# A change to a kernel

A Trainium2 kernel in raw Bass for eight cores. Each change is traced through the code before it is run; then its result is given, and at the end why.

## The inputs

From the reference program:

~~~python
kernel_name = 'mk_recurrent_d1_jaxref_r8_26de62'
~~~

The reference program's inputs, by name, type and shape, before any split over the cores:

~~~text
L0_attn_hidden_states: float32 [2, 1024, 512]
L0_attn_up_w: float32 [128, 512]
L0_attn_gate_w: float32 [128, 512]
L0_attn_local_point: float32 [128]
L0_attn_local_approx_output: float32 [512, 128]
L0_attn_fuse_weight: float32 [512, 128, 6]
L0_attn_discount_factor: float32 [6]
L0_attn_ffn_gate_w: float32 [1248, 512]
L0_attn_ffn_up_w: float32 [1248, 512]
L0_attn_ffn_down_w: float32 [512, 1248]
L0_ffn_gate_t: int32 [1792, 512]
L0_ffn_up_t: int32 [1792, 512]
L0_ffn_down_t: int32 [512, 1792]
L0_ffn_gate_s: float32 [1792]
L0_ffn_up_s: float32 [1792]
L0_ffn_down_s: float32 [512]
~~~

## The kernel

This version passes the check below.

~~~python
import math
from contextlib import ExitStack
import concourse.bass as bass
from concourse import mybir
P = 128
F32 = mybir.dt.float32
F32R = mybir.dt.float32r
F16 = mybir.dt.float16
I32 = mybir.dt.int32
ALU = mybir.AluOpType
ACT = mybir.ActivationFunctionType
CORES = 8
ALL_ROWS = 2048
ROWS = ALL_ROWS // CORES
RT = ROWS // P
H = 512
KT = H // P
S = 128
G = 6
FA, FB = 1792, 1248
JA = FA // P
JB = (FB + P - 1) // P
CW = KT * P
CHUNK = 3 * CW
GATE, UP, DOWN = PARTS = tuple(slice(i * CW, (i + 1) * CW) for i in range(3))
ORDER = "BBABABAABAABABAABAABAAAB"
UNITS = len(ORDER)
NTH = [ORDER[:u].count(ORDER[u]) for u in range(UNITS)]
UNIT_A = [u for u in range(UNITS) if ORDER[u] == "A"]
UNIT_B = [u for u in range(UNITS) if ORDER[u] == "B"]
assert len(UNIT_A) == JA and len(UNIT_B) == JB
RAW = 6
INTS = 4
WD = 4
WB = 4
HB = 3
WARM = 20
SPLIT = 2
TERM_AFTER = {u: n // 2 for n, u in enumerate(UNIT_A) if n % 2 == 0}
FUSE_AFTER = {u: n // 2 for n, u in enumerate(UNIT_A) if n % 2 == 1}
XS = 2.0 ** 11
HALF = H // 2
EPS = 1e-5
KEEP = 2.5
RESULTS = ((0, slice(0, H)), (1, slice(0, HALF)), (1, slice(HALF, H)))
GSC, USC, LP, DISC = 0, JA, 2 * JA, 2 * JA + 1
VEC = 2 * JA + 1 + G
def build(nc, x, wA, wB, wlocal, wfuse, vec, dscale, out):
    with ExitStack() as ctx:
        def sb(name, shape, dt):
            return ctx.enter_context(nc.sbuf_tensor(name, shape, dt))
        def psum(name):
            return ctx.enter_context(nc.psum_tensor(name, [P, 512], F32))
        def sem(name):
            return ctx.enter_context(nc.semaphore(name))
        xrow = sb("xrow", [P, RT, H], F32)
        xn = sb("xn", [P, RT, H], F32)
        res = xn
        xhi = sb("xhi", [P, KT, ROWS], F32R)
        xlo = sb("xlo", [P, KT, ROWS], F32R)
        xhi16 = sb("xhi16", [P, KT, ROWS], F16)
        xlo16 = sb("xlo16", [P, KT, ROWS], F16)
        bn = sb("bn", [P, RT, 6], F32)
        mv = sb("mv", [P, RT, 2], F32)
        negm = sb("negm", [P, 1], F32)
        rstd = sb("rstd", [P, RT], F32)
        eps = sb("eps", [P, 1], F32)
        unused = sb("unused", [P, 2], F32)
        ident = sb("ident", [P, P], F32)
        idle = sb("idle", [P, ROWS], F16)
        raw = sb("raw", [P, RAW, CHUNK], F32)
        wint = sb("wint", [P, INTS, 2 * CW], F16)
        wdown = sb("wdown", [P, WD, CW], F32R)
        whi = sb("whi", [P, WB, CHUNK], F32R)
        wlo = sb("wlo", [P, WB, CHUNK], F32R)
        lraw = sb("lraw", [P, 2 * CW], F32)
        lhi = sb("lhi", [P, 2 * CW], F32R)
        llo = sb("llo", [P, 2 * CW], F32R)
        fraw = sb("fraw", [P, G + 1, H], F32)
        fhi = sb("fhi", [P, G + 1, H], F32R)
        flo = sb("flo", [P, G + 1, H], F32R)
        vecs = sb("vecs", [P, VEC], F32)
        em = sb("em", [P, G], F32)
        euler = sb("euler", [P, G], F32)
        minus = sb("minus", [P, G], F32)
        dsb = sb("dsb", [P, H], F32)
        sg = sb("sg", [P, 2, ROWS], F32)
        h32 = sb("h32", [P, 2, ROWS], F32)
        hhi = sb("hhi", [P, HB, ROWS], F32R)
        hlo = sb("hlo", [P, HB, ROWS], F32R)
        up = sb("up", [P, 2, ROWS], F32)
        delta = sb("delta", [P, ROWS], F32)
        near = sb("near", [P, ROWS], F32)
        thi = sb("thi", [P, G + 1, ROWS], F32R)
        tlo = sb("tlo", [P, G + 1, ROWS], F32R)
        g = lraw[:, :].rearrange("p (i h) -> p i h", i=RT)
        late = sb("late", [P, HALF], F32)
        pair = [(psum(f"gate{i}"), psum(f"up{i}")) for i in range(2)]
        acc_a = [psum(f"acc_a{i}") for i in range(RT)]
        acc_b = [psum(f"acc_b{i}") for i in range(RT)]
        last_bank = pair[1][0]
        s_x = [sem(f"s_x{i}") for i in range(RT)]
        s_vec = sem("s_vec")
        s_ds = sem("s_ds")
        s_local = [sem(f"s_local{i}") for i in range(2)]
        s_fuse = [sem(f"s_fuse{m}") for m in range(G + 1)]
        s_part = [[sem(f"s_part{u}_{p}") for p in range(3)] for u in range(SPLIT)]
        s_raw = [sem(f"s_raw{i}") for i in range(RAW)]
        s_out = [sem(f"s_out{i}") for i in range(RT + 1)]
        s_eps = sem("s_eps")
        s_idle = sem("s_idle")
        s_xhi16 = sem("s_xhi16")
        s_xlo16 = sem("s_xlo16")
        s_scales = sem("s_scales")
        s_zero = sem("s_zero")
        s_id = sem("s_id")
        s_bn = sem("s_bn")
        s_ag = sem("s_ag")
        s_sd = sem("s_sd")
        s_neg = sem("s_neg")
        s_rs = sem("s_rs")
        s_xn = [sem(f"s_xn{i}") for i in range(RT)]
        s_T = sem("s_T")
        s_xhi = sem("s_xhi")
        s_xlo = sem("s_xlo")
        s_lhi = sem("s_lhi")
        s_llo = sem("s_llo")
        s_em = sem("s_em")
        s_pow = sem("s_pow")
        s_fhi = sem("s_fhi")
        s_flo = sem("s_flo")
        s_int = sem("s_int")
        s_wdown = sem("s_wdown")
        s_whi = sem("s_whi")
        s_wlo = sem("s_wlo")
        s_gate = sem("s_gate")
        s_up = sem("s_up")
        s_silu = sem("s_silu")
        s_free = sem("s_free")
        s_hhi = sem("s_hhi")
        s_hlo = sem("s_hlo")
        s_down = sem("s_down")
        s_dve = sem("s_dve")
        s_term = sem("s_term")
        s_ascaled = sem("s_ascaled")
        s_g = sem("s_g")
        s_s = sem("s_s")
        s_res = sem("s_res")
        block = ctx.enter_context(nc.Block())
        def banks(u):
            return pair[(u + 1) % 2]
        def landed(u, part):
            if u < SPLIT:
                return s_part[u][part], 16
            return s_raw[u % RAW], 16 * (u // RAW + (u % RAW >= SPLIT))
        def turned(i):
            return acc_b[i][:, :].rearrange("p (k r) -> p k r", k=KT)
        @block.sync
        def _(sp):
            def source(u):
                n = NTH[u]
                return (wA if ORDER[u] == "A" else wB)[:, n * CHUNK:(n + 1) * CHUNK]
            def target(u):
                to = raw[:, u % RAW, :]
                return to.bitcast(I32) if ORDER[u] == "A" else to
            for i in range(RT):
                sp.dma_start(xrow[:, i, :], x[i * P:(i + 1) * P, :]).then_inc(s_x[i], 16)
            for n in range(2):
                part = slice((1 - n) * CW, (2 - n) * CW)
                sp.dma_start(lraw[:, part], wlocal[:, part]).then_inc(s_local[n], 16)
            for u in range(SPLIT):
                for p, part in enumerate(PARTS):
                    sp.dma_start(target(u)[:, part], source(u)[:, part]).then_inc(s_part[u][p], 16)
            for u in range(SPLIT, UNITS):
                before = u - RAW
                if before >= 0:
                    if ORDER[before] == "A":
                        sp.wait_ge(s_int, NTH[before] + 1)
                        sp.wait_ge(s_wdown, NTH[before] + 1)
                    else:
                        sp.wait_ge(s_wlo, 3 * NTH[before] + 3)
                sp.dma_start(target(u), source(u)).then_inc(s_raw[u % RAW], 16)
                if u in FUSE_AFTER:
                    m = FUSE_AFTER[u]
                    sp.dma_start(fraw[:, m, :], wfuse[:, m * H:(m + 1) * H]).then_inc(s_fuse[m], 16)
            sp.dma_start(dsb[:, :], dscale).then_inc(s_ds, 16)
            for n, (i, cols) in enumerate(RESULTS):
                sp.wait_ge(s_res, n + 1)
                sp.dma_start(out[i * P:(i + 1) * P, cols], res[:, i, cols]).then_inc(s_out[n], 16)
            for n in range(len(RESULTS)):
                sp.wait_ge(s_out[n], 16)
        @block.gpsimd
        def _(pool):
            pool.memset(ident[:, :], 0.0).then_inc(s_zero, 1)
            pool.wait_ge(s_zero, 1)
            pool.affine_select(out=ident[:, :], in_=ident[:, :], compare_op=ALU.not_equal, fill=1.0, base=0,
                               pattern=[[-1, P]], channel_multiplier=1).then_inc(s_id, 1)
            pool.memset(euler[:, :], math.e).then_inc(s_pow, 1)
            pool.wait_ge(s_neg, 1)
            pool.wait_ge(s_rs, 1)
            pool.tensor_scalar(xn[:, 0, :], xrow[:, 0, :], negm[:, 0:1], rstd[:, 0:1], ALU.add, ALU.mult)\
                .then_inc(s_xn[0], 1)
            for n in range(2):
                part = slice((1 - n) * CW, (2 - n) * CW)
                pool.wait_ge(s_local[n], 16)
                pool.tensor_scalar(lhi[:, part], lraw[:, part], 1.0, 1.0, ALU.mult, ALU.mult).then_inc(s_lhi, 1)
            pool.wait_ge(s_vec, 16)
            pool.tensor_scalar(minus[:, :], vecs[:, DISC:DISC + G], -1.0, 1.0, ALU.mult, ALU.mult).then_inc(s_pow, 1)
            pool.wait_ge(s_pow, 2)
            pool.tensor_tensor(minus[:, 1:G], minus[:, 1:G], vecs[:, DISC:DISC + G - 1], ALU.add).then_inc(s_pow, 1)
            pool.wait_ge(s_pow, 3)
            pool.tensor_tensor(em[:, :], euler[:, :], minus[:, :], ALU.pow).then_inc(s_em, 1)
        @block.scalar
        def _(act):
            def integers_down(u):
                a = NTH[u]
                act.wait_ge(*landed(u, 2))
                if a >= WD:
                    act.wait_ge(s_down, UNIT_A[a - WD] + 1)
                act.activation(wdown[:, a % WD, :], raw[:, u % RAW, DOWN].bitcast(I32), ACT.Copy).then_inc(s_wdown, 1)
            def weights_high(u, p):
                b = NTH[u]
                act.wait_ge(*landed(u, p))
                if b >= WB and p == 0:
                    act.wait_ge(s_down, UNIT_B[b - WB] + 1)
                act.activation(whi[:, b % WB, PARTS[p]], raw[:, u % RAW, PARTS[p]], ACT.Copy).then_inc(s_whi, 1)
            def fuse_high(m):
                act.wait_ge(s_fuse[m], 16)
                act.activation(fhi[:, m, :], fraw[:, m, :], ACT.Copy).then_inc(s_fhi, 1)
            act.dma_start(vecs[:, :], vec).then_inc(s_vec, 16)
            act.wait_ge(s_eps, 1)
            act.activation(unused[:, 0:1], eps[:, :], ACT.Sqrt)
            for i in range(RT):
                act.wait_ge(s_ag, i + 1)
                act.activation(rstd[:, i:i + 1], mv[:, i, 1:2], ACT.Sqrt, bias=eps[:, 0:1]).then_inc(s_sd, 1)
                if i == 0:
                    act.activation(negm[:, :], mv[:, 0, 0:1], ACT.Copy, scale=-1.0).then_inc(s_neg, 1)
            for i in range(RT):
                act.wait_ge(s_T, i + 1)
                act.activation(xhi[:, :, i * P:(i + 1) * P], turned(i), ACT.Copy).then_inc(s_xhi, 1)
            act.activation(unused[:, 1:2], eps[:, :], ACT.Silu)
            weights_high(0, 0)
            weights_high(0, 1)
            for i in range(RT):
                act.wait_ge(s_xlo, i + 1)
                act.activation(xhi16[:, :, i * P:(i + 1) * P], turned(i), ACT.Copy, scale=XS).then_inc(s_xhi16, 1)
            weights_high(0, 2)
            for p in range(3):
                weights_high(1, p)
            act.wait_ge(s_scales, 2)
            for u in range(UNITS):
                coming = ORDER[u + 2] if u + 2 < UNITS else None
                act.wait_ge(s_gate, u + 2)
                act.activation(sg[:, u % 2, :], banks(u)[0][:, 0:ROWS], ACT.Silu,
                               scale=vecs[:, GSC + NTH[u]:GSC + NTH[u] + 1] if ORDER[u] == "A" else 1.0).then_inc(s_silu, 1)
                if coming == "B":
                    weights_high(u + 2, 0)
                act.wait_ge(s_free, u + 2)
                if u >= HB:
                    act.wait_ge(s_down, u - HB + 1)
                act.activation(hhi[:, u % HB, :], h32[:, u % 2, :], ACT.Copy).then_inc(s_hhi, 1)
                if coming == "A":
                    integers_down(u + 2)
                if coming == "B":
                    weights_high(u + 2, 1)
                    weights_high(u + 2, 2)
                if u in FUSE_AFTER:
                    fuse_high(FUSE_AFTER[u])
            for i in range(RT):
                act.wait_ge(s_ascaled, i + 1)
                act.activation(g[:, i, :], g[:, i, :], ACT.Silu).then_inc(s_g, 1)
        @block.vector
        def _(dve):
            steps = [0]
            def link(ins):
                steps[0] += 1
                ins.then_inc(s_dve, 1)
                dve.wait_ge(s_dve, steps[0])
            def stats(i):
                dve.wait_ge(s_x[i], 16)
                dve.bn_stats(bn[:, i, :], xrow[:, i, :]).then_inc(s_bn, 1)
            def aggregate(i):
                dve.wait_ge(s_bn, i + 1)
                dve.bn_aggr(mv[:, i, :], bn[:, i, :]).then_inc(s_ag, 1)
            def inverse(i):
                dve.wait_ge(s_sd, i + 1)
                dve.reciprocal(rstd[:, i:i + 1], rstd[:, i:i + 1]).then_inc(s_rs, 1)
            def local_low(n):
                part = slice((1 - n) * CW, (2 - n) * CW)
                dve.wait_ge(s_lhi, n + 1)
                dve.tensor_tensor(llo[:, part], lraw[:, part], lhi[:, part].bitcast(F32), ALU.subtract).then_inc(s_llo, 1)
            def weights_low(u, p):
                b, part = NTH[u], PARTS[p]
                if b >= WB and p == 0:
                    dve.wait_ge(s_down, UNIT_B[b - WB] + 1)
                dve.wait_ge(s_whi, 3 * b + p + 1)
                dve.tensor_tensor(wlo[:, b % WB, part], raw[:, u % RAW, part], whi[:, b % WB, part].bitcast(F32),
                                  ALU.subtract).then_inc(s_wlo, 1)
            def integers(u):
                a = NTH[u]
                dve.wait_ge(*landed(u, 1))
                if a >= INTS:
                    dve.wait_ge(s_up, UNIT_A[a - INTS] + 2)
                dve.tensor_scalar(wint[:, a % INTS, :], raw[:, u % RAW, 0:2 * CW].bitcast(I32), 1.0, None, ALU.mult)\
                    .then_inc(s_int, 1)
            def fuse_low(m):
                dve.wait_ge(s_fhi, m + 1)
                dve.tensor_tensor(flo[:, m, :], fraw[:, m, :], fhi[:, m, :].bitcast(F32), ALU.subtract).then_inc(s_flo, 1)
            def local_out():
                distance, projection = banks(-1)
                dve.wait_ge(s_gate, 1)
                dve.tensor_scalar(delta[:, :], distance[:, 0:ROWS], vecs[:, LP:LP + 1], None, ALU.subtract).then_inc(s_dve, 1)
                dve.wait_ge(s_up, 1)
                dve.tensor_scalar(up[:, 0, :], projection[:, 0:ROWS], 1.0, None, ALU.mult).then_inc(s_free, 1)
                steps[0] += 1
                dve.wait_ge(s_dve, steps[0])
                link(dve.scalar_tensor_tensor(out=near[:, :], in0=delta[:, :], scalar=KEEP, in1=delta[:, :],
                                              op0=ALU.is_le, op1=ALU.mult))
                link(dve.scalar_tensor_tensor(out=near[:, :], in0=delta[:, :], scalar=-KEEP, in1=near[:, :],
                                              op0=ALU.is_ge, op1=ALU.mult))
                dve.wait_ge(s_free, 1)
            def term(m):
                old, new = up[:, (m + 1) % 2, :], up[:, m % 2, :]
                if m:
                    if m == 1:
                        dve.wait_ge(s_em, 1)
                    link(dve.scalar_tensor_tensor(out=new, in0=old, scalar=em[:, m - 1:m], in1=(near if m == 5 else delta)[:, :],
                                                  op0=ALU.mult, op1=ALU.mult))
                link(dve.tensor_scalar(thi[:, m, :], new, 1.0, None, ALU.mult))
                dve.tensor_tensor(tlo[:, m, :], new, thi[:, m, :].bitcast(F32), ALU.subtract).then_inc(s_term, 1)
            dve.memset(idle[:, :], 0.0).then_inc(s_idle, 1)
            dve.memset(eps[:, :], EPS).then_inc(s_eps, 1)
            stats(0)
            aggregate(0)
            stats(1)
            inverse(0)
            aggregate(1)
            inverse(1)
            dve.wait_ge(s_rs, 2)
            dve.tensor_scalar(xn[:, 1, :], xrow[:, 1, :], mv[:, 1, 0:1], rstd[:, 1:2], ALU.subtract, ALU.mult)\
                .then_inc(s_xn[1], 1)
            for i in range(RT):
                rows = slice(i * P, (i + 1) * P)
                dve.wait_ge(s_xhi, i + 1)
                dve.tensor_tensor(xlo[:, :, rows], turned(i), xhi[:, :, rows].bitcast(F32), ALU.subtract).then_inc(s_xlo, 1)
            local_low(0)
            local_low(1)
            weights_low(0, 0)
            weights_low(0, 1)
            dve.wait_ge(s_vec, 16)
            for scales in (slice(GSC, GSC + JA), slice(USC, USC + JA)):
                dve.tensor_scalar(vecs[:, scales], vecs[:, scales], 1.0 / XS, None, ALU.mult).then_inc(s_scales, 1)
            local_out()
            for i in range(RT):
                rows = slice(i * P, (i + 1) * P)
                dve.wait_ge(s_xhi16, i + 1)
                dve.scalar_tensor_tensor(out=xlo16[:, :, rows], in0=turned(i), scalar=XS, in1=xhi16[:, :, rows],
                                         op0=ALU.mult, op1=ALU.subtract).then_inc(s_xlo16, 1)
            weights_low(0, 2)
            for p in range(3):
                weights_low(1, p)
            dve.wait_ge(s_scales, 2)
            for u in range(UNITS):
                coming = ORDER[u + 2] if u + 2 < UNITS else None
                dve.wait_ge(s_up, u + 2)
                dve.wait_ge(s_silu, u + 1)
                dve.scalar_tensor_tensor(out=h32[:, u % 2, :], in0=banks(u)[1][:, 0:ROWS],
                                         scalar=vecs[:, USC + NTH[u]:USC + NTH[u] + 1] if ORDER[u] == "A" else 1.0,
                                         in1=sg[:, u % 2, :], op0=ALU.mult, op1=ALU.mult).then_inc(s_free, 1)
                if coming == "A":
                    integers(u + 2)
                if coming == "B":
                    weights_low(u + 2, 0)
                dve.wait_ge(s_hhi, u + 1)
                dve.tensor_tensor(hlo[:, u % HB, :], h32[:, u % 2, :], hhi[:, u % HB, :].bitcast(F32), ALU.subtract)\
                    .then_inc(s_hlo, 1)
                if coming == "B":
                    weights_low(u + 2, 1)
                    weights_low(u + 2, 2)
                if u in TERM_AFTER:
                    term(TERM_AFTER[u])
                if u in FUSE_AFTER:
                    fuse_low(FUSE_AFTER[u])
            dve.wait_ge(s_ds, 16)
            dve.wait_ge(s_down, UNIT_A[-1] + 1)
            for i in range(RT):
                dve.tensor_tensor(g[:, i, :], acc_a[i][:, :], dsb[:, :], ALU.mult).then_inc(s_ascaled, 1)
            def scaled(dst, part, i, cols):
                link(dve.tensor_tensor(dst, part, g[:, i, cols], ALU.mult))
            dve.wait_ge(s_g, RT)
            for n, (i, cols) in enumerate(RESULTS):
                if n < 2:
                    dve.wait_ge(s_s, n + 1)
                scaled(res[:, i, cols], acc_b[i][:, cols], i, cols)
                whole = dve.tensor_tensor(res[:, i, cols], res[:, i, cols], xrow[:, i, cols], ALU.add)
                if n < 2:
                    whole.then_inc(s_res, 1)
                else:
                    link(whole)
                    dve.wait_ge(s_s, n + 1)
                    scaled(late[:, :], last_bank[:, 0:HALF], i, cols)
                    dve.tensor_tensor(res[:, i, cols], res[:, i, cols], late[:, :], ALU.add).then_inc(s_res, 1)
        @block.tensor
        def _(pe):
            def keep_warm(n):
                for _ in range(n):
                    pe.matmul(pair[1][0][:, 0:ROWS], idle[:, 0:P], idle[:, :], start=True, stop=True)
            def times(bank, w, rows, first=False, final=False):
                for k in range(KT):
                    ins = pe.matmul(bank[:, 0:ROWS], w[:, k * P:(k + 1) * P], rows[:, k, :],
                                    start=(first and k == 0), stop=(final and k == KT - 1))
                return ins
            def local():
                distance, projection = banks(-1)
                far, near_by = slice(CW, 2 * CW), slice(0, CW)
                pe.wait_ge(s_xhi, RT)
                pe.wait_ge(s_lhi, 1)
                times(distance, lhi[:, far], xhi, first=True)
                pe.wait_ge(s_lhi, 2)
                times(projection, lhi[:, near_by], xhi, first=True)
                pe.wait_ge(s_llo, 1)
                times(distance, llo[:, far], xhi)
                pe.wait_ge(s_xlo, RT)
                times(distance, lhi[:, far], xlo, final=True).then_inc(s_gate, 1)
                times(projection, lhi[:, near_by], xlo)
                pe.wait_ge(s_llo, 2)
                times(projection, llo[:, near_by], xhi, final=True).then_inc(s_up, 1)
            def gate_up(u):
                n = NTH[u]
                if u >= 1:
                    pe.wait_ge(s_free, u)
                gate, up_bank = banks(u)
                if ORDER[u] == "A":
                    w = wint[:, n % INTS, :]
                    pe.wait_ge(s_int, n + 1)
                    if n == 0:
                        pe.wait_ge(s_xlo16, RT)
                    times(gate, w[:, GATE], xhi16, first=True)
                    times(gate, w[:, GATE], xlo16, final=True).then_inc(s_gate, 1)
                    times(up_bank, w[:, UP], xhi16, first=True)
                    times(up_bank, w[:, UP], xlo16, final=True).then_inc(s_up, 1)
                else:
                    hi, lo = whi[:, n % WB, :], wlo[:, n % WB, :]
                    pe.wait_ge(s_wlo, 3 * n + 1)
                    times(gate, hi[:, GATE], xhi, first=True)
                    times(gate, hi[:, GATE], xlo)
                    times(gate, lo[:, GATE], xhi, final=True).then_inc(s_gate, 1)
                    pe.wait_ge(s_wlo, 3 * n + 2)
                    times(up_bank, hi[:, UP], xhi, first=True)
                    times(up_bank, hi[:, UP], xlo)
                    times(up_bank, lo[:, UP], xhi, final=True).then_inc(s_up, 1)
            def down_passes(u):
                n = NTH[u]
                if ORDER[u] == "A":
                    wd = wdown[:, n % WD, :]
                    return [(hhi, wd), (hlo, wd)]
                wd = whi[:, n % WB, DOWN]
                return [(hhi, wd), (hlo, wd), (hhi, wlo[:, n % WB, DOWN])]
            def down(u):
                n = NTH[u]
                pe.wait_ge(s_hlo, u + 1)
                if ORDER[u] == "A":
                    pe.wait_ge(s_wdown, n + 1)
                    acc, last = acc_a, n == JA - 1
                else:
                    pe.wait_ge(s_wlo, 3 * n + 3)
                    if n == 0:
                        pe.wait_ge(s_xlo16, RT)
                    acc, last = acc_b, False
                passes = down_passes(u)
                for i in range(RT):
                    for p, (h, w) in enumerate(passes):
                        ins = pe.matmul(acc[i][:, :], h[:, u % HB, i * P:(i + 1) * P], w,
                                        start=(n == 0 and p == 0), stop=(last and p == len(passes) - 1))
                ins.then_inc(s_down, 1)
            def taylor_and_last_down(bank, i, cols, start):
                rows, u = slice(i * P, (i + 1) * P), UNITS - 1
                for m in range(G + 1):
                    for p, (a, w) in enumerate(((thi, fhi), (tlo, fhi), (thi, flo))):
                        pe.matmul(bank, a[:, m, rows], w[:, m, cols], start=(start and m == 0 and p == 0), stop=False)
                pe.wait_ge(s_hlo, UNITS)
                passes = down_passes(u)
                for p, (h, w) in enumerate(passes):
                    ins = pe.matmul(bank, h[:, u % HB, rows], w[:, cols], start=False, stop=(p == len(passes) - 1))
                ins.then_inc(s_s, 1)
            pe.wait_ge(s_idle, 1)
            keep_warm(WARM)
            pe.wait_ge(s_id, 1)
            for i in range(RT):
                pe.wait_ge(s_xn[i], 1)
                for k in range(KT):
                    ins = pe.transpose(acc_b[i][:, k * P:(k + 1) * P], xn[:, i, k * P:(k + 1) * P], ident[:, :])
                ins.then_inc(s_T, 1)
            local()
            for u in range(UNITS):
                gate_up(u)
                if u >= 2:
                    down(u - 2)
            down(UNITS - 2)
            pe.wait_ge(s_wlo, 3 * JB)
            pe.wait_ge(s_term, G + 1)
            pe.wait_ge(s_flo, G + 1)
            for n, (i, cols) in enumerate(RESULTS):
                if n == 2:
                    pe.wait_ge(s_free, UNITS)
                taylor_and_last_down(last_bank[:, 0:HALF] if n == 2 else acc_b[i][:, cols], i, cols, n == 2)
def kernel(**inputs):
    import numpy as np
    import concourse.bacc as bacc
    from concourse.bass_utils import run_bass_kernel_spmd as run
    def pad_tiles(w, tiles):
        return np.concatenate([w, np.zeros((tiles * P - w.shape[0], w.shape[1]), w.dtype)])
    def first(w, tiles):
        return pad_tiles(w, tiles).reshape(tiles, P, KT, P).transpose(3, 0, 2, 1).reshape(P, tiles, CW)
    def second(w, tiles):
        return pad_tiles(w.T, tiles).reshape(tiles, P, H).transpose(1, 0, 2)
    def chunks(gate, up, down, tiles):
        return np.stack([first(gate, tiles), first(up, tiles), second(down, tiles)], axis=2).reshape(P, tiles * CHUNK)
    a = {k: np.asarray(v) for k, v in inputs.items()}
    shared = {
        "wA": chunks(a["L0_ffn_gate_t"], a["L0_ffn_up_t"], a["L0_ffn_down_t"], JA),
        "wB": chunks(a["L0_attn_ffn_gate_w"], a["L0_attn_ffn_up_w"], a["L0_attn_ffn_down_w"], JB),
        "wlocal": np.concatenate([first(a["L0_attn_up_w"], 1)[:, 0], first(a["L0_attn_gate_w"], 1)[:, 0]], axis=1),
        "wfuse": np.concatenate([a["L0_attn_local_approx_output"].T[:, None], a["L0_attn_fuse_weight"].transpose(1, 2, 0)],
                                axis=1).reshape(P, (G + 1) * H),
        "vec": np.concatenate([a["L0_ffn_gate_s"].reshape(JA, P).T, a["L0_ffn_up_s"].reshape(JA, P).T,
                               a["L0_attn_local_point"].reshape(P, 1),
                               np.broadcast_to(a["L0_attn_discount_factor"], (P, G))], axis=1),
        "dscale": np.broadcast_to(a["L0_ffn_down_s"], (P, H)),
    }
    shared = {k: np.ascontiguousarray(v) for k, v in shared.items()}
    rows = a["L0_attn_hidden_states"].reshape(CORES, ROWS, H)
    maps = [{"x": np.ascontiguousarray(rows[c]), **shared} for c in range(CORES)]
    nc = bacc.Bacc("TRN2", target_bir_lowering=False, num_devices=CORES)
    order = ("x", "wA", "wB", "wlocal", "wfuse", "vec", "dscale")
    args = [nc.dram_tensor(f"in_{k}", maps[0][k].shape, mybir.dt.from_np(maps[0][k].dtype), kind="ExternalInput").ap()
            for k in order]
    out = nc.dram_tensor("out", (ROWS, H), F32, kind="ExternalOutput").ap()
    build(nc, *args, out)
    r = run(nc, [{f"in_{k}": v for k, v in m.items()} for m in maps], core_ids=list(range(CORES)))
    return np.concatenate([r.results[c]["out"] for c in range(CORES)]).reshape(2, ALL_ROWS // 2, H)
~~~

## The check

Each version is built for the chip and then run in the instruction-level simulator with its race detector on. The run must end, and the outputs must be finite and agree with the reference within bounds. A version can fail by a data race, a semaphore race, a deadlock, NaN or inf, wrong values, a read of memory that it has not written, or a refusal by the build. The simulator fills memory that was never written with NaN and refuses most reads of bytes that still belong to an earlier tile.

## Change 1, to the kernel above

~~~diff
--- before.py
+++ after.py
@@ -23,7 +23,7 @@
 CW = KT * P
 CHUNK = 3 * CW
 GATE, UP, DOWN = PARTS = tuple(slice(i * CW, (i + 1) * CW) for i in range(3))
-ORDER = "BBABABAABAABABAABAABAAAB"
+ORDER = "BBBABAABAABAABABAABAAAAB"
 UNITS = len(ORDER)
 NTH = [ORDER[:u].count(ORDER[u]) for u in range(UNITS)]
 UNIT_A = [u for u in range(UNITS) if ORDER[u] == "A"]
@@ -34,10 +34,12 @@
 WD = 4
 WB = 4
 HB = 3
-WARM = 20
-SPLIT = 2
+WARM = 24
+FILL = 2
+SPLIT = 3
 TERM_AFTER = {u: n // 2 for n, u in enumerate(UNIT_A) if n % 2 == 0}
 FUSE_AFTER = {u: n // 2 for n, u in enumerate(UNIT_A) if n % 2 == 1}
+LOCAL_PARTS = (slice(CW, CW + CW // 2), slice(CW + CW // 2, 2 * CW), slice(0, CW))
 XS = 2.0 ** 11
 HALF = H // 2
 EPS = 1e-5
@@ -60,7 +62,7 @@
         xlo = sb("xlo", [P, KT, ROWS], F32R)
         xhi16 = sb("xhi16", [P, KT, ROWS], F16)
         xlo16 = sb("xlo16", [P, KT, ROWS], F16)
-        bn = sb("bn", [P, RT, 6], F32)
+        bn = sb("bn", [P, RT, 2, 6], F32)
         mv = sb("mv", [P, RT, 2], F32)
         negm = sb("negm", [P, 1], F32)
         rstd = sb("rstd", [P, RT], F32)
@@ -96,13 +98,14 @@
         g = lraw[:, :].rearrange("p (i h) -> p i h", i=RT)
         late = sb("late", [P, HALF], F32)
         pair = [(psum(f"gate{i}"), psum(f"up{i}")) for i in range(2)]
-        acc_a = [psum(f"acc_a{i}") for i in range(RT)]
-        acc_b = [psum(f"acc_b{i}") for i in range(RT)]
+        turned = ctx.enter_context(nc.psum_tensor("turned", [P, KT, 512], F32))
+        acc_a = [turned[:, i, :] for i in range(RT)]
+        acc_b = [turned[:, RT + i, :] for i in range(RT)]
         last_bank = pair[1][0]
-        s_x = [sem(f"s_x{i}") for i in range(RT)]
+        s_x = [[sem(f"s_x{i}_{n}") for n in range(2)] for i in range(RT)]
         s_vec = sem("s_vec")
         s_ds = sem("s_ds")
-        s_local = [sem(f"s_local{i}") for i in range(2)]
+        s_local = [sem(f"s_local{i}") for i in range(3)]
         s_fuse = [sem(f"s_fuse{m}") for m in range(G + 1)]
         s_part = [[sem(f"s_part{u}_{p}") for p in range(3)] for u in range(SPLIT)]
         s_raw = [sem(f"s_raw{i}") for i in range(RAW)]
@@ -121,7 +124,8 @@
         s_rs = sem("s_rs")
         s_xn = [sem(f"s_xn{i}") for i in range(RT)]
         s_T = sem("s_T")
-        s_xhi = sem("s_xhi")
+        s_xhi_act = sem("s_xhi_act")
+        s_xhi_dve = sem("s_xhi_dve")
         s_xlo = sem("s_xlo")
         s_lhi = sem("s_lhi")
         s_llo = sem("s_llo")
@@ -131,8 +135,8 @@
         s_flo = sem("s_flo")
         s_int = sem("s_int")
         s_wdown = sem("s_wdown")
-        s_whi = sem("s_whi")
-        s_wlo = sem("s_wlo")
+        s_whi = [sem(f"s_whi{p}") for p in range(3)]
+        s_wlo = [sem(f"s_wlo{p}") for p in range(3)]
         s_gate = sem("s_gate")
         s_up = sem("s_up")
         s_silu = sem("s_silu")
@@ -153,8 +157,9 @@
             if u < SPLIT:
                 return s_part[u][part], 16
             return s_raw[u % RAW], 16 * (u // RAW + (u % RAW >= SPLIT))
-        def turned(i):
-            return acc_b[i][:, :].rearrange("p (k r) -> p k r", k=KT)
+        halves = [slice(n * HALF, (n + 1) * HALF) for n in range(2)]
+        def both(n):
+            return slice(2 * n, 2 * n + 2)
         @block.sync
         def _(sp):
             def source(u):
@@ -163,14 +168,14 @@
             def target(u):
                 to = raw[:, u % RAW, :]
                 return to.bitcast(I32) if ORDER[u] == "A" else to
-            for i in range(RT):
-                sp.dma_start(xrow[:, i, :], x[i * P:(i + 1) * P, :]).then_inc(s_x[i], 16)
-            for n in range(2):
-                part = slice((1 - n) * CW, (2 - n) * CW)
+            for i, n in ((0, 0), (0, 1), (1, 1)):
+                sp.dma_start(xrow[:, i, halves[n]], x[i * P:(i + 1) * P, halves[n]]).then_inc(s_x[i][n], 16)
+            for n, part in enumerate(LOCAL_PARTS):
                 sp.dma_start(lraw[:, part], wlocal[:, part]).then_inc(s_local[n], 16)
-            for u in range(SPLIT):
-                for p, part in enumerate(PARTS):
-                    sp.dma_start(target(u)[:, part], source(u)[:, part]).then_inc(s_part[u][p], 16)
+            for u, p in ((0, 0), (0, 1), (1, 0), (1, 1), (0, 2), (2, 0), (2, 1), (1, 2), (2, 2)):
+                sp.dma_start(target(u)[:, PARTS[p]], source(u)[:, PARTS[p]]).then_inc(s_part[u][p], 16)
+                if u == 0 and p == 1:
+                    sp.dma_start(vecs[:, :], vec).then_inc(s_vec, 16)
             for u in range(SPLIT, UNITS):
                 before = u - RAW
                 if before >= 0:
@@ -178,7 +183,8 @@
                         sp.wait_ge(s_int, NTH[before] + 1)
                         sp.wait_ge(s_wdown, NTH[before] + 1)
                     else:
-                        sp.wait_ge(s_wlo, 3 * NTH[before] + 3)
+                        for p in range(3):
+                            sp.wait_ge(s_wlo[p], NTH[before] + 1)
                 sp.dma_start(target(u), source(u)).then_inc(s_raw[u % RAW], 16)
                 if u in FUSE_AFTER:
                     m = FUSE_AFTER[u]
@@ -200,8 +206,7 @@
             pool.wait_ge(s_rs, 1)
             pool.tensor_scalar(xn[:, 0, :], xrow[:, 0, :], negm[:, 0:1], rstd[:, 0:1], ALU.add, ALU.mult)\
                 .then_inc(s_xn[0], 1)
-            for n in range(2):
-                part = slice((1 - n) * CW, (2 - n) * CW)
+            for n, part in enumerate(LOCAL_PARTS):
                 pool.wait_ge(s_local[n], 16)
                 pool.tensor_scalar(lhi[:, part], lraw[:, part], 1.0, 1.0, ALU.mult, ALU.mult).then_inc(s_lhi, 1)
             pool.wait_ge(s_vec, 16)
@@ -223,11 +228,11 @@
                 act.wait_ge(*landed(u, p))
                 if b >= WB and p == 0:
                     act.wait_ge(s_down, UNIT_B[b - WB] + 1)
-                act.activation(whi[:, b % WB, PARTS[p]], raw[:, u % RAW, PARTS[p]], ACT.Copy).then_inc(s_whi, 1)
+                act.activation(whi[:, b % WB, PARTS[p]], raw[:, u % RAW, PARTS[p]], ACT.Copy).then_inc(s_whi[p], 1)
             def fuse_high(m):
                 act.wait_ge(s_fuse[m], 16)
                 act.activation(fhi[:, m, :], fraw[:, m, :], ACT.Copy).then_inc(s_fhi, 1)
-            act.dma_start(vecs[:, :], vec).then_inc(s_vec, 16)
+            act.dma_start(xrow[:, 1, halves[0]], x[P:2 * P, halves[0]]).then_inc(s_x[1][0], 16)
             act.wait_ge(s_eps, 1)
             act.activation(unused[:, 0:1], eps[:, :], ACT.Sqrt)
             for i in range(RT):
@@ -235,21 +240,21 @@
                 act.activation(rstd[:, i:i + 1], mv[:, i, 1:2], ACT.Sqrt, bias=eps[:, 0:1]).then_inc(s_sd, 1)
                 if i == 0:
                     act.activation(negm[:, :], mv[:, 0, 0:1], ACT.Copy, scale=-1.0).then_inc(s_neg, 1)
-            for i in range(RT):
-                act.wait_ge(s_T, i + 1)
-                act.activation(xhi[:, :, i * P:(i + 1) * P], turned(i), ACT.Copy).then_inc(s_xhi, 1)
+            for k in (0, 2):
+                act.wait_ge(s_T, k + 1)
+                act.activation(xhi[:, k, :], turned[:, k, 0:ROWS], ACT.Copy).then_inc(s_xhi_act, 1)
             act.activation(unused[:, 1:2], eps[:, :], ACT.Silu)
             weights_high(0, 0)
             weights_high(0, 1)
-            for i in range(RT):
-                act.wait_ge(s_xlo, i + 1)
-                act.activation(xhi16[:, :, i * P:(i + 1) * P], turned(i), ACT.Copy, scale=XS).then_inc(s_xhi16, 1)
-            weights_high(0, 2)
-            for p in range(3):
-                weights_high(1, p)
-            act.wait_ge(s_scales, 2)
+            for n in range(2):
+                act.wait_ge(s_xlo, n + 1)
+                act.activation(xhi16[:, both(n), :], turned[:, both(n), 0:ROWS], ACT.Copy, scale=XS).then_inc(s_xhi16, 1)
+            weights_high(1, 0)
+            weights_high(1, 1)
             for u in range(UNITS):
                 coming = ORDER[u + 2] if u + 2 < UNITS else None
+                if u == UNIT_A[0]:
+                    act.wait_ge(s_scales, 2)
                 act.wait_ge(s_gate, u + 2)
                 act.activation(sg[:, u % 2, :], banks(u)[0][:, 0:ROWS], ACT.Silu,
                                scale=vecs[:, GSC + NTH[u]:GSC + NTH[u] + 1] if ORDER[u] == "A" else 1.0).then_inc(s_silu, 1)
@@ -259,6 +264,9 @@
                 if u >= HB:
                     act.wait_ge(s_down, u - HB + 1)
                 act.activation(hhi[:, u % HB, :], h32[:, u % 2, :], ACT.Copy).then_inc(s_hhi, 1)
+                if u == 0:
+                    weights_high(0, 2)
+                    weights_high(1, 2)
                 if coming == "A":
                     integers_down(u + 2)
                 if coming == "B":
@@ -276,26 +284,25 @@
                 steps[0] += 1
                 ins.then_inc(s_dve, 1)
                 dve.wait_ge(s_dve, steps[0])
-            def stats(i):
-                dve.wait_ge(s_x[i], 16)
-                dve.bn_stats(bn[:, i, :], xrow[:, i, :]).then_inc(s_bn, 1)
+            def stats(i, n):
+                dve.wait_ge(s_x[i][n], 16)
+                dve.bn_stats(bn[:, i, n, :], xrow[:, i, halves[n]]).then_inc(s_bn, 1)
             def aggregate(i):
-                dve.wait_ge(s_bn, i + 1)
-                dve.bn_aggr(mv[:, i, :], bn[:, i, :]).then_inc(s_ag, 1)
+                dve.wait_ge(s_bn, 2 * i + 2)
+                dve.bn_aggr(mv[:, i, :], bn[:, i, :, :]).then_inc(s_ag, 1)
             def inverse(i):
                 dve.wait_ge(s_sd, i + 1)
                 dve.reciprocal(rstd[:, i:i + 1], rstd[:, i:i + 1]).then_inc(s_rs, 1)
-            def local_low(n):
-                part = slice((1 - n) * CW, (2 - n) * CW)
-                dve.wait_ge(s_lhi, n + 1)
+            def local_low(part, pieces):
+                dve.wait_ge(s_lhi, pieces)
                 dve.tensor_tensor(llo[:, part], lraw[:, part], lhi[:, part].bitcast(F32), ALU.subtract).then_inc(s_llo, 1)
             def weights_low(u, p):
                 b, part = NTH[u], PARTS[p]
                 if b >= WB and p == 0:
                     dve.wait_ge(s_down, UNIT_B[b - WB] + 1)
-                dve.wait_ge(s_whi, 3 * b + p + 1)
+                dve.wait_ge(s_whi[p], b + 1)
                 dve.tensor_tensor(wlo[:, b % WB, part], raw[:, u % RAW, part], whi[:, b % WB, part].bitcast(F32),
-                                  ALU.subtract).then_inc(s_wlo, 1)
+                                  ALU.subtract).then_inc(s_wlo[p], 1)
             def integers(u):
                 a = NTH[u]
                 dve.wait_ge(*landed(u, 1))
@@ -308,17 +315,19 @@
                 dve.tensor_tensor(flo[:, m, :], fraw[:, m, :], fhi[:, m, :].bitcast(F32), ALU.subtract).then_inc(s_flo, 1)
             def local_out():
                 distance, projection = banks(-1)
+                dve.wait_ge(s_vec, 16)
                 dve.wait_ge(s_gate, 1)
                 dve.tensor_scalar(delta[:, :], distance[:, 0:ROWS], vecs[:, LP:LP + 1], None, ALU.subtract).then_inc(s_dve, 1)
                 dve.wait_ge(s_up, 1)
                 dve.tensor_scalar(up[:, 0, :], projection[:, 0:ROWS], 1.0, None, ALU.mult).then_inc(s_free, 1)
                 steps[0] += 1
                 dve.wait_ge(s_dve, steps[0])
+                dve.wait_ge(s_free, 1)
+            def nearby():
                 link(dve.scalar_tensor_tensor(out=near[:, :], in0=delta[:, :], scalar=KEEP, in1=delta[:, :],
                                               op0=ALU.is_le, op1=ALU.mult))
                 link(dve.scalar_tensor_tensor(out=near[:, :], in0=delta[:, :], scalar=-KEEP, in1=near[:, :],
                                               op0=ALU.is_ge, op1=ALU.mult))
-                dve.wait_ge(s_free, 1)
             def term(m):
                 old, new = up[:, (m + 1) % 2, :], up[:, m % 2, :]
                 if m:
@@ -330,35 +339,36 @@
                 dve.tensor_tensor(tlo[:, m, :], new, thi[:, m, :].bitcast(F32), ALU.subtract).then_inc(s_term, 1)
             dve.memset(idle[:, :], 0.0).then_inc(s_idle, 1)
             dve.memset(eps[:, :], EPS).then_inc(s_eps, 1)
-            stats(0)
+            stats(0, 0)
+            stats(0, 1)
             aggregate(0)
-            stats(1)
+            stats(1, 0)
             inverse(0)
+            stats(1, 1)
             aggregate(1)
             inverse(1)
             dve.wait_ge(s_rs, 2)
-            dve.tensor_scalar(xn[:, 1, :], xrow[:, 1, :], mv[:, 1, 0:1], rstd[:, 1:2], ALU.subtract, ALU.mult)\
-                .then_inc(s_xn[1], 1)
-            for i in range(RT):
-                rows = slice(i * P, (i + 1) * P)
-                dve.wait_ge(s_xhi, i + 1)
-                dve.tensor_tensor(xlo[:, :, rows], turned(i), xhi[:, :, rows].bitcast(F32), ALU.subtract).then_inc(s_xlo, 1)
-            local_low(0)
-            local_low(1)
+            for n in range(2):
+                dve.tensor_scalar(xn[:, 1, halves[n]], xrow[:, 1, halves[n]], mv[:, 1, 0:1], rstd[:, 1:2], ALU.subtract, ALU.mult)\
+                    .then_inc(s_xn[1], 1)
+            for k in (1, 3):
+                dve.wait_ge(s_T, k + 1)
+                dve.tensor_scalar(xhi[:, k, :], turned[:, k, 0:ROWS], 1.0, None, ALU.mult).then_inc(s_xhi_dve, 1)
+            for n in range(2):
+                dve.wait_ge(s_xhi_act, n + 1)
+                dve.wait_ge(s_xhi_dve, n + 1)
+                dve.tensor_tensor(xlo[:, both(n), :], turned[:, both(n), 0:ROWS], xhi[:, both(n), :].bitcast(F32), ALU.subtract)\
+                    .then_inc(s_xlo, 1)
+            local_low(slice(CW, 2 * CW), 2)
+            local_low(slice(0, CW), 3)
             weights_low(0, 0)
             weights_low(0, 1)
+            local_out()
+            weights_low(1, 0)
+            weights_low(1, 1)
             dve.wait_ge(s_vec, 16)
             for scales in (slice(GSC, GSC + JA), slice(USC, USC + JA)):
                 dve.tensor_scalar(vecs[:, scales], vecs[:, scales], 1.0 / XS, None, ALU.mult).then_inc(s_scales, 1)
-            local_out()
-            for i in range(RT):
-                rows = slice(i * P, (i + 1) * P)
-                dve.wait_ge(s_xhi16, i + 1)
-                dve.scalar_tensor_tensor(out=xlo16[:, :, rows], in0=turned(i), scalar=XS, in1=xhi16[:, :, rows],
-                                         op0=ALU.mult, op1=ALU.subtract).then_inc(s_xlo16, 1)
-            weights_low(0, 2)
-            for p in range(3):
-                weights_low(1, p)
             dve.wait_ge(s_scales, 2)
             for u in range(UNITS):
                 coming = ORDER[u + 2] if u + 2 < UNITS else None
@@ -374,9 +384,19 @@
                 dve.wait_ge(s_hhi, u + 1)
                 dve.tensor_tensor(hlo[:, u % HB, :], h32[:, u % 2, :], hhi[:, u % HB, :].bitcast(F32), ALU.subtract)\
                     .then_inc(s_hlo, 1)
+                if u == 0:
+                    weights_low(0, 2)
+                    weights_low(1, 2)
                 if coming == "B":
                     weights_low(u + 2, 1)
                     weights_low(u + 2, 2)
+                if u == 0:
+                    for n in range(2):
+                        dve.wait_ge(s_xhi16, n + 1)
+                        dve.scalar_tensor_tensor(out=xlo16[:, both(n), :], in0=turned[:, both(n), 0:ROWS], scalar=XS,
+                                                 in1=xhi16[:, both(n), :], op0=ALU.mult, op1=ALU.subtract).then_inc(s_xlo16, 1)
+                if u == 2:
+                    nearby()
                 if u in TERM_AFTER:
                     term(TERM_AFTER[u])
                 if u in FUSE_AFTER:
@@ -410,42 +430,57 @@
                     ins = pe.matmul(bank[:, 0:ROWS], w[:, k * P:(k + 1) * P], rows[:, k, :],
                                     start=(first and k == 0), stop=(final and k == KT - 1))
                 return ins
-            def local():
+            def some(bank, w, rows, k, first=False, final=False):
+                return pe.matmul(bank[:, 0:ROWS], w[:, k * P:(k + 1) * P], rows[:, k, :], start=first, stop=final)
+            def local_and_first():
                 distance, projection = banks(-1)
+                gate, up_bank = banks(0)
                 far, near_by = slice(CW, 2 * CW), slice(0, CW)
-                pe.wait_ge(s_xhi, RT)
-                pe.wait_ge(s_lhi, 1)
-                times(distance, lhi[:, far], xhi, first=True)
-                pe.wait_ge(s_lhi, 2)
+                for k in range(KT):
+                    pe.wait_ge(s_lhi, k // 2 + 1)
+                    pe.wait_ge(s_xhi_dve if k % 2 else s_xhi_act, k // 2 + 1)
+                    some(distance, lhi[:, far], xhi, k, first=(k == 0))
+                keep_warm(FILL)
+                pe.wait_ge(s_lhi, 3)
                 times(projection, lhi[:, near_by], xhi, first=True)
+                for k in range(KT):
+                    pe.wait_ge(s_xlo, k // 2 + 1)
+                    some(distance, lhi[:, far], xlo, k)
+                times(projection, lhi[:, near_by], xlo)
                 pe.wait_ge(s_llo, 1)
-                times(distance, llo[:, far], xhi)
-                pe.wait_ge(s_xlo, RT)
-                times(distance, lhi[:, far], xlo, final=True).then_inc(s_gate, 1)
-                times(projection, lhi[:, near_by], xlo)
+                times(distance, llo[:, far], xhi, final=True).then_inc(s_gate, 1)
+                pe.wait_ge(s_whi[0], 1)
+                times(gate, whi[:, 0, GATE], xhi, first=True)
                 pe.wait_ge(s_llo, 2)
                 times(projection, llo[:, near_by], xhi, final=True).then_inc(s_up, 1)
+                pe.wait_ge(s_whi[1], 1)
+                times(up_bank, whi[:, 0, UP], xhi, first=True)
+                times(gate, whi[:, 0, GATE], xlo)
+                pe.wait_ge(s_wlo[0], 1)
+                times(gate, wlo[:, 0, GATE], xhi, final=True).then_inc(s_gate, 1)
+                times(up_bank, whi[:, 0, UP], xlo)
+                pe.wait_ge(s_wlo[1], 1)
+                times(up_bank, wlo[:, 0, UP], xhi, final=True).then_inc(s_up, 1)
             def gate_up(u):
                 n = NTH[u]
-                if u >= 1:
-                    pe.wait_ge(s_free, u)
+                pe.wait_ge(s_free, u)
                 gate, up_bank = banks(u)
                 if ORDER[u] == "A":
                     w = wint[:, n % INTS, :]
                     pe.wait_ge(s_int, n + 1)
                     if n == 0:
-                        pe.wait_ge(s_xlo16, RT)
+                        pe.wait_ge(s_xlo16, 2)
                     times(gate, w[:, GATE], xhi16, first=True)
                     times(gate, w[:, GATE], xlo16, final=True).then_inc(s_gate, 1)
                     times(up_bank, w[:, UP], xhi16, first=True)
                     times(up_bank, w[:, UP], xlo16, final=True).then_inc(s_up, 1)
                 else:
                     hi, lo = whi[:, n % WB, :], wlo[:, n % WB, :]
-                    pe.wait_ge(s_wlo, 3 * n + 1)
+                    pe.wait_ge(s_wlo[0], n + 1)
                     times(gate, hi[:, GATE], xhi, first=True)
                     times(gate, hi[:, GATE], xlo)
                     times(gate, lo[:, GATE], xhi, final=True).then_inc(s_gate, 1)
-                    pe.wait_ge(s_wlo, 3 * n + 2)
+                    pe.wait_ge(s_wlo[1], n + 1)
                     times(up_bank, hi[:, UP], xhi, first=True)
                     times(up_bank, hi[:, UP], xlo)
                     times(up_bank, lo[:, UP], xhi, final=True).then_inc(s_up, 1)
@@ -463,9 +498,9 @@
                     pe.wait_ge(s_wdown, n + 1)
                     acc, last = acc_a, n == JA - 1
                 else:
-                    pe.wait_ge(s_wlo, 3 * n + 3)
+                    pe.wait_ge(s_wlo[2], n + 1)
                     if n == 0:
-                        pe.wait_ge(s_xlo16, RT)
+                        pe.wait_ge(s_xlo16, 2)
                     acc, last = acc_b, False
                 passes = down_passes(u)
                 for i in range(RT):
@@ -486,18 +521,20 @@
             pe.wait_ge(s_idle, 1)
             keep_warm(WARM)
             pe.wait_ge(s_id, 1)
-            for i in range(RT):
-                pe.wait_ge(s_xn[i], 1)
-                for k in range(KT):
-                    ins = pe.transpose(acc_b[i][:, k * P:(k + 1) * P], xn[:, i, k * P:(k + 1) * P], ident[:, :])
-                ins.then_inc(s_T, 1)
-            local()
-            for u in range(UNITS):
+            pe.wait_ge(s_xn[0], 1)
+            for k in range(KT):
+                pe.transpose(turned[:, k, 0:P], xn[:, 0, k * P:(k + 1) * P], ident[:, :])
+            for k in range(KT):
+                pe.wait_ge(s_xn[1], k // 2 + 1)
+                pe.transpose(turned[:, k, P:2 * P], xn[:, 1, k * P:(k + 1) * P], ident[:, :]).then_inc(s_T, 1)
+            keep_warm(FILL)
+            local_and_first()
+            for u in range(1, UNITS):
                 gate_up(u)
                 if u >= 2:
                     down(u - 2)
             down(UNITS - 2)
-            pe.wait_ge(s_wlo, 3 * JB)
+            pe.wait_ge(s_wlo[2], JB)
             pe.wait_ge(s_term, G + 1)
             pe.wait_ge(s_flo, G + 1)
             for n, (i, cols) in enumerate(RESULTS):
~~~

### Trace

1. The diff, in order.
- `ORDER` rewritten; `WARM` 24, `FILL` 2, `SPLIT` 3, `LOCAL_PARTS` new.
- `bn` grows to [P, RT, 2, 6].
- PSUM: one `turned` [P, 4, 512] replaces four banks; `acc_a` and `acc_b` become views of it.
- Semaphores: `s_x` 2x2, `s_local` 3, `s_xhi` split by engine, `s_whi` and `s_wlo` split by part.
- SP: half-row loads of x, three local loads, nine part loads, `vec` moved here; reuse waits on `s_wlo[p]`.
- Pool: three pieces of `lhi`.
- ACT: x row 1 half 0 load, `xhi` k=0,2, `xhi16` in two pairs, down parts moved into u=0, `s_scales` wait moved.
- DVE: half stats, `xhi` k=1,3, `xlo`, `local_out`/`nearby` split, `xlo16` moved into u=0.
- PE: transposes by bank, `local_and_first`, loop from u=1, new waits.

2. `ORDER`. B sits at 0,1,2,4,7,10,13,15,18,23, ten of them; A at 3,5,6,8,9,11,12,14,16,17,19,20,21,22, fourteen. Both asserts hold (JB = 10, JA = 14). `TERM_AFTER` gives m 0..6 at 3,6,9,12,16,19,21, and `FUSE_AFTER` gives 0..6 at 5,8,11,14,17,20,22.

3. `landed` with SPLIT 3. Units 0 to 2 use `s_part`. Unit 3 is slot 3, 16*(0+1)=16; unit 6 is slot 0, 16*(1+0)=16; unit 9 is slot 3, 32; unit 23 is slot 5, 16*(3+1)=64, the fourth load of that slot (5, 11, 17, 23). Each reload waits for consumption of the earlier one, so no two loads of one slot are in flight.

4. PSUM space and banks. Four `pair` banks, then 4*512*4 = 8192 bytes: eight banks, 16 KiB. Each k row is 2 KiB, one bank. `acc_a` is banks k=0,1 and `acc_b` k=2,3; every matmul output stays in one bank.

5. Do the second transposes spoil the first? Row tile 0 writes columns 0:128 of each bank, row tile 1 columns 128:256. The Trainium skill (PSUM) states that `first_mm` clears bits and not data, so the first half remains. `s_T` rises once per k with tile 1, and matmuls complete in program order, so `s_T >= k+1` covers both halves of bank k.

6. Can ACT and DVE meet in one bank? The PSUM page counts even two reads as a collision.
- ACT reads bank 0 at `s_T` 1 and bank 2 at 3; DVE reads bank 1 at 2 and bank 3 at 4. PE is then at later banks.
- `xlo` n=0 reads banks 0,1 after `s_xhi_act >= 1`, `s_xhi_dve >= 1`; ACT may be in bank 2. n=1 reads 2,3 after `s_xhi_act >= 2`.
- `xhi16` n=0 reads 0,1 after `s_xlo >= 1` while DVE is in 2,3; n=1 waits for 2.
- `xlo16` n waits `s_xhi16 >= n+1`.
All are disjoint or ordered.

7. Do accumulators overwrite `turned` early? The first acc write is `down(0)` at PE u=2: `pe.wait_ge(s_xlo16, 2)` with n == 0. The first `acc_a` write is `down(3)`, later on the same queue. Both `xlo16` instructions follow every other read of `turned`. Closed.

8. Statistics. `aggregate(0)` waits `s_bn` 2, `aggregate(1)` waits 4; increments are (0,0),(0,1),(1,0),(1,1). Each half of 256 has its own six numbers and equal count. Each `s_x[i][n]` has one DMA, including the one issued by ACT. Pool reads `xrow[:, 0]` after `s_rs >= 1`, which follows both half waits on DVE.

9. `xn[:, 1]` halves raise `s_xn[1]` to 1 and 2 from one engine; PE k=0,1 need 1 and read columns 0:256, k=2,3 need 2.

10. `lhi`. The pieces are 512:768, 768:1024, 0:512. PE k=0,1 read 512:768 at `s_lhi` 1; k=2,3 read the next at 2; projection waits 3. `local_low` uses 2 and 3 for the matching ranges. `llo` 1 is far, 2 is near, as PE expects. For `xhi`, k=0,2 map to ACT counts 1,2 and k=1,3 to DVE counts 1,2.

11. Banks in `local_and_first`. distance and projection are pair[0]; gate and up are pair[1]. `keep_warm(FILL)` writes pair[1][0], before gate's `first=True`. The open groups lie in four different banks. `s_gate` goes 1 (distance), 2 (gate); `s_up` likewise. DVE reads pair[0][0] at `s_gate` 1 while PE writes only pair[0][1] and pair[1]; it reads pair[0][1] after `s_up` 1, when PE is in pair[1] until `gate_up(1)` waits `s_free >= 1`.

12. Is there a start-up cycle? PE needs `s_whi[0]`, `s_whi[1]` at 1: ACT supplies them before `xhi16`. It needs `s_wlo[0]`, `s_wlo[1]` at 1: DVE supplies them before `local_out`. `local_out` waits for `s_up` 1, which needs `s_llo` 2 and `s_whi[0]` 1, both earlier. `weights_low(1, p)` needs ACT's count 2, given after `xhi16`, which needs only `s_xlo`. ACT then waits `s_gate` 2, DVE `s_up` 2: both follow on PE.

13. Trip u=0. ACT: silu, high(2,0), hhi, high(0,2), (1,2), (2,1), (2,2). DVE: h32, low(2,0), hlo, low(0,2), (1,2), (2,1), (2,2), `xlo16`. Per part the unit order is 0,1,2, so `s_whi[p] >= b+1` names the right unit. Part 2 would have come out of step with one shared counter, but the split closes it. PE u=2 needs `s_wlo[0]`, `s_wlo[1]` at 3 and `s_free` 2, all available without `down(0)`.

14. Middle and last slots. Unit 7 is b=4, slot 0: waits `s_down >= 1`, posted at PE u=2. Unit 18, b=8, waits 8. Unit 22, a=13: ACT trip 20 waits `s_down >= 18`, posted at PE u=19; `integers` waits `s_up >= 19`, also met. Unit 23, b=9, slot 1, needs `s_down >= 11`. `hhi` at u waits `down(u-3)`, done at PE u-1. SP reload of slot 0 for unit 6 waits all three `s_wlo` at 1.

15. `vecs`. `local_out` now waits `s_vec` itself and reads column 28; scaling touches 0:28 only. ACT first reads a scale at u=3, behind `s_scales >= 2`. `nearby` runs at u=2, after `delta` was waited on through `s_dve` 1, and before term 5 at u=19. `term(0)` at u=3 reads `up[:, 0]`, covered by the `s_free` wait.

16. Ending. The last trips use `whi` and `wlo` down parts behind `s_wlo[2] >= 10`, and `s_hlo >= 24`. `last_bank` is pair[1][0], last used by unit 22, released by `s_free >= 24`. `down(22)` gives the `s_down` 23 that DVE awaits before reading `acc_a`.

17. Weighing. No count, bank or buffer comes out unordered. The riskiest new access is the use of all four future accumulator banks for the transposed x, read late by `xlo16`; `pe.wait_ge(s_xlo16, 2)` in `down` closes it. What remains is a builder objection to the three-dimensional `bn_aggr` input or the four-bank PSUM tensor, for which no line gives a reason. The forecast is a pass.

Verdict before the run: it passes the check (chance of passing: 85 in 100).

### Result

The version passed the check.

## Why change 1 passed

A near version failed with a data race:

~~~text
RaceCondition: Single-core race (core 0)
WRITE(raw) without proper synchronization with prior op READ(raw) which is DVE instruction #32, but this WRITE is only synchronized with DVE instructions through #31. The current op is SDMA packets on HWDGE queue of SP (qSPDynamicHW) engines 0,1,2,3,4,5,6,7,8,9,10,11,12,13,14,15 (#20 on engine 0).
Prior Instruction I-484 : DVE TensorTensor wait:S[s_whi2]>=1 out=[dt.float32r@wlo_set+1024:[[6144, 128], [1, 512]]] in=[dt.float32@raw_set+1024:[[9216, 128], [1, 512]], dt.float32@whi_set+1024:[[6144, 128], [1, 512]]] op=AluOpType.subtract  update:S[s_wlo2]++1
[cut]
~~~

From that version to this one:

~~~diff
--- before.py
+++ after.py
@@ -184,5 +184,6 @@
                         sp.wait_ge(s_wdown, NTH[before] + 1)
                     else:
-                        sp.wait_ge(s_wlo[2], NTH[before] + 1)
+                        for p in range(3):
+                            sp.wait_ge(s_wlo[p], NTH[before] + 1)
                 sp.dma_start(target(u), source(u)).then_inc(s_raw[u % RAW], 16)
                 if u in FUSE_AFTER:
@@ -264,4 +265,7 @@
                     act.wait_ge(s_down, u - HB + 1)
                 act.activation(hhi[:, u % HB, :], h32[:, u % 2, :], ACT.Copy).then_inc(s_hhi, 1)
+                if u == 0:
+                    weights_high(0, 2)
+                    weights_high(1, 2)
                 if coming == "A":
                     integers_down(u + 2)
@@ -269,7 +273,4 @@
                     weights_high(u + 2, 1)
                     weights_high(u + 2, 2)
-                if u == 0:
-                    weights_high(0, 2)
-                    weights_high(1, 2)
                 if u in FUSE_AFTER:
                     fuse_high(FUSE_AFTER[u])
@@ -384,15 +385,15 @@
                 dve.tensor_tensor(hlo[:, u % HB, :], h32[:, u % 2, :], hhi[:, u % HB, :].bitcast(F32), ALU.subtract)\
                     .then_inc(s_hlo, 1)
+                if u == 0:
+                    weights_low(0, 2)
+                    weights_low(1, 2)
                 if coming == "B":
                     weights_low(u + 2, 1)
                     weights_low(u + 2, 2)
                 if u == 0:
-                    weights_low(0, 2)
                     for n in range(2):
                         dve.wait_ge(s_xhi16, n + 1)
                         dve.scalar_tensor_tensor(out=xlo16[:, both(n), :], in0=turned[:, both(n), 0:ROWS], scalar=XS,
                                                  in1=xhi16[:, both(n), :], op0=ALU.mult, op1=ALU.subtract).then_inc(s_xlo16, 1)
-                if u == 1:
-                    weights_low(1, 2)
                 if u == 2:
                     nearby()
~~~

The riskiest place is part 2 of units 0 and 1, postponed into trip u=0. `s_wlo[p]` counts completions, and every consumer takes the count `n + 1` to mean its own unit. That holds only if DVE issues part 2 in unit order. Here `weights_low(0, 2)` and `weights_low(1, 2)` precede `weights_low(2, 2)`, so counts 1, 2, 3 belong to units 0, 1, 2. SP's wait at 1 before unit 6 refills raw slot 0 therefore covers unit 0's last read.

In the near version DVE issued `weights_low(2, 2)` first, then `weights_low(0, 2)`. Count 1 belonged to unit 2. SP's `sp.wait_ge(s_wlo[2], NTH[before] + 1)` could pass with part 2 of unit 0 still unread. The message fits: the unprotected READ is the subtract at `raw_set+1024` with `wait:S[s_whi2]>=1`, which is `weights_low(0, 2)`, DVE #32, with synchronization only through #31.

The added waits on parts 0 and 1 would not cure that, since the old order still lets unit 2 meet the part 2 wait (not run). The original kernel had one `s_wlo` and finished all parts of units 0 and 1 before the loop, in count order. The deciding rule comes from the code and the message: where one engine's compute instructions raise a semaphore, a count names an instruction only by issue order.

On a chip. No chip run of this version is shown, and a pass in the simulator leaves that open.

The trace in hindsight. The forecast was right. Step 13 decided it with "Per part the unit order is 0,1,2", the order that the near version broke. Step 13's closing phrase, "but the split closes it", is incomplete: the near version had the split too and raced, so the split closes the case only together with that order. Step 14 gives SP's three waits at 1 without linking them to it, and step 17 names `xlo16` as the riskiest access instead. The recounted orders, slots, banks and `s_down` values agree with the code. The pass settles step 17's doubt about the builder accepting the `bn_aggr` input and the four-bank tensor, in the build and simulator.

To carry over. When work on early units is postponed into a loop that also prepares later units, list the increments of each counting semaphore in issue order and check that every waited value still names the intended unit, above all the wait before a buffer is refilled by DMA.
